# A change to a kernel

A Trainium2 kernel in raw Bass. Each change is traced through the code before it is run; then its result is given, and at the end why.

## The inputs

From the reference program:

~~~python
kernel_name = 'mk_adaln_d1_jaxref_r8_571bf2'
~~~

The reference program's inputs, by name, type and shape:

~~~text
L0_attn_X: float32 [4, 256, 256]
L0_attn_W_in: float32 [768, 256]
L0_attn_b_in: float32 [768]
L0_attn_W_out: float32 [256, 256]
L0_attn_b_out: float32 [256]
L0_ffn_router_w: float32 [8, 256]
L0_ffn_Wg: float32 [8, 704, 256]
L0_ffn_Wu: float32 [8, 704, 256]
L0_ffn_Wd: float32 [8, 256, 704]
L0_c: float32 [4, 256]
L0_wmod: float32 [256, 1536]
~~~

## The kernel

This version passes the check below. Parts that the changes do not touch are left out, as marked.

~~~python
from contextlib import ExitStack
import numpy as np
import concourse.bass as bass
from concourse import mybir
ALU = mybir.AluOpType
ACT = mybir.ActivationFunctionType
AX = mybir.AxisListType
F32 = mybir.dt.float32
U32 = mybir.dt.uint32
I32 = mybir.dt.int32
P = 128
B, S, D = 4, 256, 256
E, F = 8, 704
TOKENS = B * S
TT = TOKENS // P
TB = S // P
DC = D // P
# ... lines 18 to 21 left out
ROW = D + 4
# ... lines 23 to 29 left out
MODS = 6
SHIFT_A, SCALE_A, GATE_A, SHIFT_B, SCALE_B, GATE_B = range(MODS)
# ... lines 32 to 38 left out
C_ID, C_TRI, C_ONE = 0, P, 2 * P
# ... lines 40 to 43 left out
C_COLS = C_TOKEN + 2 * TT
R_C, R_BIN, R_BOUT, R_ROUTER = 0, B * DC, B * DC + 6, B * DC + 8
R_ALL = R_ROUTER + E * DC
T_BOUT = R_BOUT - R_BIN
def shape_constants():
    keep = np.zeros((P, C_COLS), np.float32)
# ... lines 50 to 71 left out
def layer(nc, X, W_in, b_in, W_out, b_out, router_w, Wg, Wu, Wd, cond, wmod,
          keep_d, swap_d, rot_feature_d, rot_token_d, out):
    ctx = ExitStack()
    with ctx:
        def sb(name, cols, dt=F32, parts=P):
            return ctx.enter_context(nc.sbuf_tensor(name, [parts, cols], dt))
# ... lines 78 to 82 left out
        bank = [ctx.enter_context(nc.psum_tensor(f"bank{i}", [P, 512], F32)) for i in range(8)]
# ... lines 84 to 87 left out
        rows1 = sb("rows1", TT * ROW)
        rows2 = sb("rows2", TT * ROW)
        gate_b = sb("gate_b", B * D)
        keep = sb("keep", C_COLS)
# ... lines 92 to 101 left out
        stats = sb("stats", TT * 6)
        mean_var = sb("mean_var", TT * 2)
        var_eps = sb("var_eps", TT)
        rstd = sb("rstd", TT)
        stats2 = sb("stats2", TT * 6)
        mean_var2 = sb("mean_var2", TT * 2)
        var_eps2 = sb("var_eps2", TT)
        rstd2 = sb("rstd2", TT)
        ksq = sb("ksq", TT)
        ksq_max = sb("ksq_max", TT)
# ... lines 112 to 118 stand in the diff
            def take(n):
                at[0] += n
                return buf[:, at[0] - n:at[0]]
# ... lines 122 to 130 stand in the diff
        rot_token = early2(4 * P)
        late1, late2 = under(W1, 6 * W1_EXP), under(W2, 6 * W2_EXP)
        hT = late1(DC * TOKENS)
        mod_b = late1(B * 2 * D)
        wA = late1(2 * DC * D)
        w_outT = late1(DC * D)
        kv = late2(2 * TB * 2 * D)
        rot_feature = late2(2 * S)
        sink = late2(D)
        ksw = late2(D)
# ... lines 141 to 148 stand in the diff
        y_sb = [staged[1][:, D + F + r * D:D + F + (r + 1) * D] for r in range(2)]
        act = staged[2][:, 0:F]
        actT = staged[2][:, F:F + FC * P]
        dest = [sb(f"dest{r}", 1, U32) for r in range(2)]
# ... lines 153 to 161 stand in the diff
        til = sb("til", 24 * E)
        tile_e = sb("tile_e", 24)
        tile_ei = sb("tile_ei", 24, I32)
        slot_i = [sb(f"slot_i{k}", TT, U32) for k in range(2)]
        def v3(ap, a):
            return ap.rearrange("p (a b) -> p a b", a=a)
        def turned(k):
            return keep[:, C_ID:C_ID + P] if k == P else keep[0:k, C_ID:C_ID + k]
# ... lines 170 to 172 left out
        def kv_b(b):
            return kv[:, (b % 2) * TB * 2 * D:(b % 2 + 1) * TB * 2 * D]
        def kv_at(b, t):
            return kv_b(b)[:, t * 2 * D:(t + 1) * 2 * D]
        def kvp_col(b, t, dc):
            return (b * TB + t) * D + dc * P
# ... lines 179 to 187 stand in the diff
        x_in = [sem(f"x_in{b}") for b in range(B)]
        staged_in = [sem(f"staged_in{r}") for r in range(STAGED)]
        xs_in = [sem(f"xs_in{r}") for r in range(4)]
        y_out = [sem(f"y_out{r}") for r in range(2)]
        wmod_in = [sem(f"wmod_in{n}") for n in range(3)]
        part_in = [sem(f"part_in{b}") for b in range(B)]
# ... lines 194 to 201 stand in the diff
        route_last = route_mid + ROUTE_GROUPS
        def by_act(g):
            return g % 2 == 0 or route_first <= g < route_last
        def wait_turned(eng, upto):
            eng.wait_ge(s["turn_act"], sum(by_act(g) for g in range(upto)))
            eng.wait_ge(s["turn_dve"], sum(not by_act(g) for g in range(upto)))
        def wait_out(eng, g):
            n = sum(by_act(h) == by_act(g) for h in range(g + 1))
            eng.wait_ge(s["turn_act" if by_act(g) else "turn_dve"], n)
        def step_groups(k):
            at = FIRST + sum(STEP_GROUPS[:k])
            return range(at, at + STEP_GROUPS[k])
        def matrix_place(e, m):
            return (3 * e + m) % STAGED, (3 * e + m) // STAGED
        def last_group(q):
# ... lines 217 to 227 stand in the diff
        def group_moves(g):
            if g < 3:
                return [(0, 512, P, v3(w_inT, DC)[:, :, 2 * g * P:2 * g * P + 2 * P], DC)]
            if g == 3:
                return [(0, 256, P, v3(w_inT, DC)[:, :, 6 * P:7 * P], DC)]
            if g == 4:
                return [(0, 512, P, w_outT, None)]
            e, k = (g - FIRST) // GROUPS_E, (g - FIRST) % GROUPS_E
# ... lines 236 to 251 left out
        def at_step(k, off):
            b = k - off
            return [b] if 0 <= b < B else []
# ... lines 255 to 263 left out
        def _(sp):
            def load_x(b):
                sp.dma_start(v3(x[:, b * TB * D:(b + 1) * TB * D], TB),
                             X[b].rearrange("(t p) d -> p t d", p=P)).then_inc(x_in[b], 16)
            def load_wmod(n):
                sp.dma_start(v3(wmod_sb, DC)[:, :, 2 * n * D:2 * (n + 1) * D],
                             wmod.rearrange("(c p) n -> p c n", p=P)[:, :, 2 * n * D:2 * (n + 1) * D]
                             ).then_inc(wmod_in[n], 16)
            sp.dma_start(keep[:], keep_d).then_inc(s["const_in"], 16)
            load_wmod(0)
# ... lines 274 to 283 stand in the diff
                load_x(b)
            def load_matrix(q):
                e, m = divmod(q, 3)
                r = q % STAGED
                if q >= STAGED:
                    sp.wait_ge(s["turn_done"], last_group(q - STAGED) + 1)
                if m < 2:
                    W = (Wg, Wu)[m]
                    full = (FC - 1) * P
                    sp.dma_start(v3(staged[r][:, 0:(FC - 1) * D], FC - 1),
                                 W[e, 0:full].rearrange("(c p) d -> p c d", p=P)).then_inc(staged_in[r], 16)
                    sp.dma_start(staged[r][0:F_LAST, (FC - 1) * D:FC * D], W[e, full:F]).then_inc(staged_in[r], 16)
                else:
# ... lines 297 to 303 stand in the diff
            sp.wait_ge(s["modrow_out"], 16)
            for b in range(B):
                sp.dma_start(mod_b[:, b * 2 * D:(b + 1) * 2 * D],
                             modrow_d[b:b + 1, 0:2 * D].to_broadcast([P, 2 * D])).then_inc(s["modb_in"], 16)
                sp.dma_start(gate_b[:, b * D:(b + 1) * D],
                             modrow_d[b:b + 1, 2 * D:3 * D].to_broadcast([P, D])).then_inc(s["gateb_in"], 16)
            sp.wait_ge(s["empty_ok"], 2)
            sp.dma_start(slots_d.rearrange("(j p) n -> p j n", p=P),
                         empty[:].rearrange("p (a n) -> p a n", a=1).to_broadcast([P, SLOT_TILES, ROW])).then_inc(s["empty_out"], 16)
            for q in range(STAGED, 3 * E):
                load_matrix(q)
            sp.wait_ge(s["slots_out"], 16 * 2 * TT)
            sp.wait_ge(s["turn_done"], ALL_GROUPS)
            def load_slots(i, r):
                if not (isinstance(i, int) and i == 0):
                    sp.wait_ge(s["y_ok"], 4 * i + r - 3)
                sp.dma_start(xs[r], slots_d[bass.ds((4 * i + r) * P, P), :]).then_inc(xs_in[r], 16)
# ... lines 321 to 327 left out
            for r in range(2):
                sp.wait_ge(y_out[r], 16 * len(range(r, SLOT_TILES, 2)))
# ... lines 330 to 334 left out
            for b in range(B):
                sp.wait_ge(s["fin_ok"], b + 1)
# ... lines 337 to 340 left out
        def _(pe):
            def turn(g):
# ... lines 343 to 345 left out
                if g < 3:
                    for j in range(2):
                        for dc in range(DC):
                            ec = 2 * g + j
                            mm = pe.transpose(bk[:, (dc * 2 + j) * P:(dc * 2 + j + 1) * P],
                                              w_in_nat[:, ec * D + dc * P:ec * D + (dc + 1) * P], turned(P))
                elif g == 3:
                    for dc in range(DC):
                        mm = pe.matmul(bk[:, dc * P:(dc + 1) * P], w_in_nat[:, dc * P:(dc + 1) * P],
                                       swap[:], start=True, stop=True)
                elif g == 4:
                    for ec in range(DC):
                        for dc in range(DC):
                            mm = pe.transpose(bk[:, dc * D + ec * P:dc * D + (ec + 1) * P],
                                              w_out_nat[:, ec * D + dc * P:ec * D + (dc + 1) * P], turned(P))
                else:
                    e, k = (g - FIRST) // GROUPS_E, (g - FIRST) % GROUPS_E
                    if k < 6:
# ... lines 364 to 367 left out
                        for fc in (2 * n, 2 * n + 1):
                            rows = min(P, F - fc * P)
                            for kc in range(DC):
                                c = kc * PIECES[n] + (fc % 2) * P
                                mm = pe.transpose(bk[:, c:c + rows],
                                                  staged[r][0:rows, fc * D + kc * P:fc * D + (kc + 1) * P],
                                                  turned(rows))
                    else:
# ... lines 376 to 379 left out
                        for fc in (2 * n, 2 * n + 1):
                            rows = min(P, F - fc * P)
                            for hc in range(DC):
                                c = (fc % 2) * D + hc * P
                                mm = pe.transpose(bk[0:rows, c:c + P],
                                                  staged[r][:, hc * F + fc * P:hc * F + fc * P + rows], turned(P))
                mm.then_inc(s["turn_done"], 1)
            def mod_rows(n):
                pe.wait_ge(wmod_in[n], 16)
                for kc in range(DC):
                    mm = pe.matmul(bank[3 + n][0:B, :], condT[:, kc * B:(kc + 1) * B],
# ... lines 391 to 398 stand in the diff
            pe.wait_ge(s["const_in"], 16)
            pe.wait_ge(s["condsrc"], 16)
            pe.transpose(bank[2][:, 0:R_BIN], small_rows[0:R_BIN, :], turned(R_BIN)).then_inc(s["cond_done"], 1)
            pe.wait_ge(s["cond_ok"], 1)
            mod_rows(0)
            pe.wait_ge(s["smallsrc"], 16 * 4)
# ... lines 405 to 411 stand in the diff
                    pe.wait_ge(s["xn_ok"], b + 1)
                    if b:
                        pe.wait_ge(s["hT_ok"], DC * b)
                    else:
                        pe.wait_ge(s["smallT_ok"], 1)
# ... lines 417 to 423 stand in the diff
                    pe.wait_ge(s["small_in"], 16)
                    turn(3)
                    pe.wait_ge(s["modA_ok"], 1)
                    pe.matmul(bank[6][:, 3 * DC * B:3 * DC * B + 1], swap[:], smallT[:, 0:1],
                              start=True, stop=True).then_inc(s["bq_done"], 1)
                    mod_rows(1)
# ... lines 430 to 436 stand in the diff
                    pe.wait_ge(s["q1_ok"], min(k - 1, B))
                    if b:
                        pe.wait_ge(s["asum_ok"], b)
                    for dc in range(DC):
                        for t in range(TB):
                            mm = pe.matmul(bank[6][:, S + dc:S + dc + 1], kvp[:, kvp_col(b, t, dc):kvp_col(b, t, dc) + P],
                                           kinv[:, b * TB + t:b * TB + t + 1],
                                           start=(t == 0), stop=(t == TB - 1))
                    mm.then_inc(s["a_done"], 1)
                for b in at_step(k, 1):
# ... lines 447 to 453 stand in the diff
                            pe.wait_ge(s["kvsb_ok"], TB * (b - 1) + t + 1)
                        for dc in range(DC):
                            col = dc * TOKENS + b * S + t * P
                            mm = pe.matmul(bank[3 + t][:, :], hT[:, col:col + P],
                                           v3(w_inT, DC)[:, dc, D:3 * D], start=(dc == 0), stop=(dc == DC - 1))
                        mm.then_inc(s["kv_done"], 1)
# ... lines 460 to 464 left out
                    for bk, c, w0 in ((5, 0, 0), (5, S, 6 * P), (6, 0, P)):
                        for dc in range(DC):
                            mm = pe.matmul(bank[bk][:, c:c + S], v3(w_inT, DC)[:, dc, w0:w0 + P],
                                           hT[:, dc * TOKENS + b * S:dc * TOKENS + (b + 1) * S],
                                           start=(dc == 0), stop=(dc == DC - 1))
                    mm.then_inc(s["q_done"], 1)
                for b in at_step(k, 4):
# ... lines 472 to 475 left out
                    for ec in range(DC):
                        for dc in range(DC):
                            c = (b % 2) * DC * D + dc * D + ec * P
                            mm = pe.matmul(bank[7][:, ec * S:(ec + 1) * S], wA[:, c:c + P],
                                           qT[:, dc * TOKENS + b * S:dc * TOKENS + (b + 1) * S],
                                           start=(dc == 0), stop=(dc == DC - 1))
                    mm.then_inc(s["y_done"], 1)
                for b in at_step(k, 5):
# ... lines 484 to 488 left out
                    for t in range(TB):
                        for dc in range(DC):
                            mm = pe.transpose(bank[5][:, t * D + dc * P:t * D + (dc + 1) * P],
                                              hT[:, dc * TOKENS + b * S + t * P:dc * TOKENS + b * S + (t + 1) * P],
                                              turned(P))
                    mm.then_inc(s["tz_done"], 1)
                for b in at_step(k, 6):
                    pe.wait_ge(s["h2_ok"], b + 1)
                    if b:
                        pe.wait_ge(s["h2T_ok"], b)
                    for t in range(TB):
                        for dc in range(DC):
                            c = (b * TB + t) * ROW + dc * P
                            mm = pe.transpose(bank[2][:, dc * S + t * P:dc * S + (t + 1) * P],
                                              rows1[:, c:c + P], turned(P))
                    mm.then_inc(s["th_done"], 1)
                for b in at_step(k, 7):
                    pe.wait_ge(s["h2T_ok"], b + 1)
                    for t in range(TB):
                        for dc in range(DC):
                            mm = pe.matmul(bank[3][:, (b * TB + t) * E:(b * TB + t + 1) * E],
                                           h2T[:, dc * S + t * P:dc * S + (t + 1) * P],
                                           smallT_r[:, :, dc], start=(dc == 0), stop=(dc == DC - 1))
                    mm.then_inc(s["r_done"], 1)
                for g in step_groups(k):
# ... lines 514 to 528 stand in the diff
            def turn_slots(i, c):
                pe.wait_ge(xs_in[c % 4], 16 * (i + c // 4) + 16)
                for dc in range(DC):
                    mm = pe.transpose(bank[0][:, dc * P:(dc + 1) * P], xs[c % 4][:, dc * P:(dc + 1) * P], turned(P))
                mm.then_inc(s["xt_done"], 1)
            def gate_up(i, c):
                e = pe.value_load(tile_ei[0:1, bass.ds(4 * i + c, 1)], min_val=0, max_val=E - 1)
                pe.wait_ge(s["slotT_ok"], 4 * i + c + 1)
                for n, w in enumerate(PIECES):
                    for kc in range(DC):
                        mm = pe.matmul(bank[2 + n][:, 0:2 * w], slotT[:, kc * P:(kc + 1) * P],
                                       W1[:, bass.ds(e * W1_EXP + (kc * W1_COLS + 2 * PIECE * n), 2 * w)],
                                       start=(kc == 0), stop=(kc == DC - 1))
                    mm.then_inc(s["gu_done"], 1)
                return e
            def turn_act(i, c):
                pe.wait_ge(s["act_ok"], len(PIECES) * (4 * i + c + 1))
                for fc in range(FC):
                    rows = min(P, F - fc * P)
                    bk, col = (bank[5], fc * P) if fc < 4 else (bank[6], (fc - 4) * P)
                    mm = pe.transpose(bk[0:rows, col:col + P], act[:, fc * P:fc * P + rows], turned(P))
                    if fc == 3:
                        mm.then_inc(s["at_done"], 1)
                mm.then_inc(s["at_done"], 1)
            def down(i, c):
# ... lines 554 to 558 left out
                for fc in range(FC):
                    rows = min(P, F - fc * P)
                    mm = pe.matmul(bank[7][:, 0:D], actT[0:rows, fc * P:(fc + 1) * P],
# ... lines 562 to 566 left out
            pe.wait_ge(s["tile_ok"], 1)
# ... lines 568 to 577 left out
        def _(sc):
            sc.dma_start(small_rows[:], cond.rearrange("b (c p) -> (b c) p", p=P)).then_inc(s["condsrc"], 16)
            r0 = R_BOUT - R_BIN
            r1 = R_ROUTER - R_BIN
            sc.dma_start(rest_rows[0:r0, :], b_in.rearrange("(c p) -> c p", p=P)).then_inc(s["smallsrc"], 16)
            sc.dma_start(rest_rows[r0:r1, :], b_out.rearrange("(c p) -> c p", p=P)).then_inc(s["smallsrc"], 16)
            sc.dma_start(rest_rows[r1:, :], router_w.rearrange("e (c p) -> (e c) p", p=P)).then_inc(s["smallsrc"], 32)
            sc.dma_start(swap[:], swap_d).then_inc(s["small_in"], 16)
            sc.wait_ge(s["cond_done"], 1)
# ... lines 587 to 590 left out
            def turn_out(g):
                sc.wait_ge(s["turn_done"], g + 1)
                evacuate(copy, g).then_inc(s["turn_act"], 1)
            turn_out(0)
            for k in range(STEPS):
                for b in at_step(k, 0):
                    sc.wait_ge(s["t_done"], b + 1)
                    if b == 0:
                        sc.wait_ge(s["modA_ok"], 1)
                    for dc in range(DC):
                        sc.activation(hT[:, dc * TOKENS + b * S:dc * TOKENS + (b + 1) * S],
                                      bank[2][:, dc * S:(dc + 1) * S], ACT.Identity,
# ... lines 603 to 608 stand in the diff
                        sc.wait_ge(s["mod_ok"], 1)
                    for t in range(TB):
                        sc.wait_ge(s["kvsb_ok"], b * TB + t + 1)
                        if b or t:
                            sc.wait_ge(s["ksq_ok"], b * TB + t)
                        sc.activation(sink, kv_at(b, t)[:, 0:D], ACT.Square,
                                      accum_out=ksq[:, b * TB + t:b * TB + t + 1]).then_inc(s["ksq_ok"], 1)
                    sc.wait_ge(s["q_done"], b + 1)
                    sc.activation(qT[:, TOKENS + b * S:TOKENS + (b + 1) * S], bank[6][:, 0:S], ACT.Identity,
                                  bias=smallT[:, 1:2]).then_inc(s["q1_ok"], 1)
                    for dc in range(DC):
                        h = hT[:, dc * TOKENS + b * S:dc * TOKENS + (b + 1) * S]
                        sc.activation(h, h, ACT.Identity, scale=modcol(GATE_A, dc, b),
                                      bias=gate_bias[:, dc * B + b:dc * B + b + 1]).then_inc(s["hg_ok"], 1)
                for b in at_step(k, 6):
# ... lines 624 to 629 stand in the diff
                        sc.wait_ge(s["sub_ok"], 1)
                        sc.activation(rt[1][:], rt[0][:], ACT.Exp).then_inc(s["expo_ok"], 1)
                    if by_act(g):
                        wait_places(sc, g)
                        turn_out(g)
            for g in range(route_mid, ALL_GROUPS):
                if by_act(g):
                    wait_places(sc, g)
                    turn_out(g)
            def slots_out(i, c):
                sc.wait_ge(s["xt_done"], 4 * i + c + 1)
                sc.activation(slotT, bank[0][:, 0:D], ACT.Copy).then_inc(s["slotT_ok"], 1)
            def tile_step(i, c):
                for n, w in enumerate(PIECES):
                    sc.wait_ge(s["gu_done"], len(PIECES) * (4 * i + c) + n + 1)
                    sc.activation(sig[:, n * PIECE:n * PIECE + w], bank[2 + n][:, 0:w], ACT.Silu).then_inc(s["sig_ok"], 1)
                if not (isinstance(i, int) and c == SLOT_TILES - 1):
                    slots_out(i, c + 1)
                sc.wait_ge(s["at_done"], 2 * (4 * i + c) + 2)
                sc.activation(actT[:, 4 * P:5 * P], bank[6][:, 0:P], ACT.Copy)
                sc.activation(actT[0:F_LAST, 5 * P:6 * P], bank[6][0:F_LAST, P:2 * P], ACT.Copy).then_inc(s["actT_a"], 1)
            sc.wait_ge(s["turn_done"], ALL_GROUPS)
            slots_out(0, 0)
            turns(sc, tile_step)
        def bc_mid(ap, n):
            return ap.rearrange("p (a m) -> p a m", a=1).to_broadcast([P, n, ap.shape[1]])
# ... lines 656 to 661 stand in the diff
            ve.tensor_tensor(v3(rt[0][:], TT), v3(lg[:], TT), bc_last(r8[0][:], E), ALU.subtract).then_inc(s["sub_ok"], 1)
            rev = bc_mid(keep[:, C_REV:C_REV + E], TT)
            cur, mx = lg, r8[0]
            for n, sel in ((0, rt[3]), (1, rt[4])):
                if n:
                    link(ve.scalar_tensor_tensor(rt[2][:], rt[3][:], -3.0e38, lg[:], ALU.mult, ALU.add))
                    link(ve.tensor_reduce(r8[1][:], v3(rt[2][:], TT), AX.X, ALU.max))
                    cur, mx = rt[2], r8[1]
                link(ve.tensor_tensor(v3(sel[:], TT), v3(cur[:], TT), bc_last(mx[:], E), ALU.is_equal))
# ... lines 671 to 677 stand in the diff
                link(ve.tensor_tensor(rt[6][:], rt[1][:], sel[:], ALU.mult))
                link(ve.tensor_reduce(r8[3 + n][:], v3(rt[6][:], TT), AX.X, ALU.add))
            link(ve.tensor_tensor(r8[5][:], r8[3][:], r8[4][:], ALU.add))
            link(ve.reciprocal(r8[5][:], r8[5][:]))
            rows = [v3(r[:], TT) for r in (rows1, rows2)]
            ve.wait_ge(s["y_done"], B)
            for n in range(2):
                ve.tensor_tensor(rows[n][:, :, WEIGHT], r8[3 + n][:], r8[5][:], ALU.mult)
                ve.tensor_copy(rows[n][:, :, DEST], keep[:, C_TOKEN + n * TT:C_TOKEN + (n + 1) * TT])
                ve.memset(rows[n][:, :, WEIGHT + 1:ROW], 0.0)
            ve.wait_ge(s["cnt_done"], 1)
# ... lines 689 to 697 left out
            for n, sel in ((0, rt[3]), (1, rt[4])):
                link(ve.tensor_tensor(rt[6][:], rt[7][:], sel[:], ALU.mult))
                link(ve.tensor_reduce(r8[6][:], v3(rt[6][:], TT), AX.X, ALU.add))
                ve.tensor_copy(slot_i[n][:], r8[6][:]).then_inc(s["slots_ok"], 1)
                ve.wait_ge(s["slots_ok"], n + 1)
            link(ve.tensor_tensor(v3(til[:], 24), bc_mid(incl, 24), bc_last(keep[:, C_TILE:C_TILE + 24], E), ALU.is_le))
            link(ve.tensor_reduce(tile_e[:], v3(til[:], 24), AX.X, ALU.add))
            ve.tensor_scalar(tile_ei[:], tile_e[:], float(E - 1), None, ALU.min).then_inc(s["tile_ok"], 1)
        @block.vector
        def _(ve):
            links = [0]
            def link(ins):
                links[0] += 1
                ins.then_inc(s["dchain"], 1)
                ve.wait_ge(s["dchain"], links[0])
            def turn_out(g):
                ve.wait_ge(s["turn_done"], g + 1)
                evacuate(ve.tensor_copy, g).then_inc(s["turn_dve"], 1)
            def norm_stats(b, src, st, mv, ve_, inc_st, inc_ve):
                for t in range(TB):
                    j = b * TB + t
                    ve.bn_stats(st[:, j * 6:(j + 1) * 6], src[:, j * D:(j + 1) * D]).then_inc(s[inc_st], 1)
                for t in range(TB):
                    j = b * TB + t
                    ve.wait_ge(s[inc_st], 2 * b * TB + t + 1)
                    ve.bn_aggr(mv[:, 2 * j:2 * j + 2], st[:, j * 6:(j + 1) * 6]).then_inc(s[inc_st], 1)
                ve.wait_ge(s[inc_st], 2 * (b + 1) * TB)
                ve.tensor_scalar(ve_[:, b * TB:(b + 1) * TB],
                                 mv[:, 2 * b * TB:2 * (b + 1) * TB].rearrange("p (t c) -> p t c", c=2)[:, :, 1],
# ... lines 727 to 749 stand in the diff
                link(ve.tensor_scalar(t1, g, -1.0, None, ALU.mult))
                link(ve.tensor_tensor(t1, t1, g, ALU.max))
                ve.tensor_scalar(t2, g, 0.0, 2.0, ALU.is_ge, ALU.mult)
# ... lines 753 to 770 stand in the diff
            link(guard(ga, gatetmp[:, 0:n8], gatetmp[:, n8:2 * n8]))
            for dc in range(DC):
# ... lines 773 to 789 stand in the diff
                    ve.wait_ge(s["asum_ok"], b + 1)
                    if b >= 2:
                        ve.wait_ge(s["y_done"], b - 1)
                    for dc in range(DC):
                        c = (b % 2) * DC * D + dc * D
                        ve.tensor_scalar(wA[:, c:c + D], w_outT[:, dc * D:(dc + 1) * D],
                                         attn_sum[:, b * DC + dc:b * DC + dc + 1], None, ALU.mult).then_inc(s["wA_ok"], 1)
                for b in at_step(k, 1):
# ... lines 798 to 800 left out
                    for t in range(TB):
                        ve.wait_ge(s["kv_done"], b * TB + t + 1)
                        if b >= 2:
                            ve.wait_ge(s["kvp_ok"], b - 1)
                        ve.tensor_tensor(kv_at(b, t), bank[3 + t][:], bias_kv, ALU.add).then_inc(s["kvsb_ok"], 1)
                    ve.wait_ge(s["q_done"], b + 1)
                    if b:
                        ve.wait_ge(s["qr_ok"], b)
                    ve.scalar_tensor_tensor(qsin, bank[5][:, S:2 * S], bias_q[:, 0:1], rot_feature[:, S:2 * S],
# ... lines 810 to 815 stand in the diff
                    for dc in range(DC):
                        h = hT[:, dc * TOKENS + b * S:dc * TOKENS + (b + 1) * S]
                        ve.scalar_tensor_tensor(h, bank[7][:, dc * S:(dc + 1) * S], modcol(GATE_A, dc, b), h,
                                                ALU.mult, ALU.add).then_inc(s["z_ok"], 1)
                for b in at_step(k, 5):
                    ve.wait_ge(s["tz_done"], b + 1)
                    xb = x[:, b * TB * D:(b + 1) * TB * D]
# ... lines 823 to 842 stand in the diff
                if not by_act(g):
                    wait_places(ve, g)
                    turn_out(g)
            def mult_pieces(i, c):
                for n, w in enumerate(PIECES):
                    ve.wait_ge(s["sig_ok"], len(PIECES) * (4 * i + c) + n + 1)
                    ve.tensor_tensor(act[:, n * PIECE:n * PIECE + w], bank[2 + n][:, w:2 * w],
                                     sig[:, n * PIECE:n * PIECE + w], ALU.mult).then_inc(s["act_ok"], 1)
            def result(i, c, r):
# ... lines 852 to 855 left out
                ve.tensor_scalar(y_sb[r], bank[7][:, 0:D], xs[c % 4][:, WEIGHT:WEIGHT + 1], None,
                                 ALU.mult).then_inc(s["y_ok"], 1)
# ... lines 858 to 866 left out
            for b in range(B):
# ... lines 868 to 872 left out
                ve.tensor_tensor(x[:, cols], part1[:, cols], x[:, cols], ALU.add).then_inc(s["fin_ok"], 1)
        @block.gpsimd
        def _(po):
            po.memset(empty[:], 0.0).then_inc(s["empty_ok"], 1)
            po.wait_ge(s["empty_ok"], 1)
            po.memset(empty[:, DEST:DEST + 1], float(NOWHERE)).then_inc(s["empty_ok"], 1)
            po.wait_ge(s["half_ok"], 1)
            kc_ = [0]
            def klink(ins):
# ... lines 882 to 889 stand in the diff
                for b in at_step(k, 1):
                    if b == 0:
                        po.wait_ge(s["rott_in"], 16)
                    po.wait_ge(s["q0_ok"], 2 * (b + 1))
                    q = qT[:, b * S:(b + 1) * S]
                    po.tensor_tensor(q, q, qsin, ALU.add).then_inc(s["qr_ok"], 1)
                    po.wait_ge(s["kvsb_ok"], TB * (b + 1))
                    kvb = v3(kv_b(b), TB)
# ... lines 898 to 901 left out
                    po.wait_ge(s["ksq_ok"], TB * (b + 1))
                    if b:
                        po.wait_ge(s["kvp_ok"], b)
                    for t in range(TB):
                        kt = kv_at(b, t)[:, 0:P].rearrange("p (i two) -> p i two", two=2)[:, :, ::-1]
                        ins = po.tensor_tensor(ksw[:, t * P:(t + 1) * P].rearrange("p (i two) -> p i two", two=2), kt,
                                               rot_token[:, (2 + t) * P:(3 + t) * P].rearrange("p (i two) -> p i two", two=2),
                                               ALU.mult)
                    klink(ins)
                    klink(po.tensor_tensor(k1, k1, v3(rot_token[:, 0:2 * P], TB), ALU.mult))
                    klink(po.tensor_tensor(k1, k1, kr, ALU.add))
                    po.tensor_tensor(v3(kvp[:, b * TB * D:(b + 1) * TB * D], TB), kvb[:, :, 0:D], kvb[:, :, D:2 * D],
                                     ALU.mult).then_inc(s["kvp_ok"], 1)
                    cols = slice(b * TB, (b + 1) * TB)
# ... lines 916 to 938 stand in the diff
                for t in range(TT):
                    po.indirect_dma_start(slots_d, bass.IndirectOffsetOnAxis(slot_i[n][:, t:t + 1], 0),
                                          rows[:, t * ROW:(t + 1) * ROW], None,
                                          bounds_check=SLOTS - 1, oob_is_err=False).then_inc(s["slots_out"], 16)
            last_part = po.to_reg(2 * TOKENS - 1)
            for j in range(SLOT_TILES):
                r = j % 2
                po.wait_ge(s["y_ok"], j + 1)
# ... lines 947 to 962 left out
~~~

## The check

Each version is built for the chip and then run in the instruction-level simulator with its race detector on. The run must end, and the outputs must be finite and agree with the reference within bounds. A version can fail by a data race, a semaphore race, a deadlock, NaN or inf, wrong values, a read of memory that it has not written, or a refusal by the build. The simulator fills memory that was never written with NaN and refuses most reads of bytes that still belong to an earlier tile.

## Change 1, to the kernel above

~~~diff
--- before.py
+++ after.py
@@ -112,7 +112,8 @@
         kinv = sb("kinv", TT)
         attn_sum = sb("attn_sum", B * DC)
         modrow = sb("modrow", MODS * D, parts=B)
-        modtmp = sb("modtmp", 2 * D, parts=B)
+        scratch = sb("scratch", 2 * D)
+        modtmp = scratch[0:B, :]
         empty = sb("empty", ROW)
         def under(buf, start):
             at = [start]
@@ -122,9 +123,8 @@
             return take
         early1, early2 = under(W1, 4 * W1_EXP), under(W2, 4 * W2_EXP)
         wmod_sb = early1(DC * MODS * D)
-        w_space = wmod_sb
         w_inT = early1(DC * 7 * P)
-        xn = early1(TB * D)
+        xn = [early1(TB * D), wmod_sb[:, 2 * MODS * D - TB * D:]]
         w_in_nat = early2(6 * D)
         w_out_nat = early2(DC * D)
         bias_kv = early2(2 * D)
@@ -141,8 +141,8 @@
         qT = rows2[:, 0:DC * TOKENS]
         kvp = rows1[:, 0:TT * D]
         qsin = sb("qsin", S)[:]
-        xn2 = [w_space[:, k * TB * D:(k + 1) * TB * D] for k in range(2)]
-        h2T = w_space[:, 2 * TB * D:2 * TB * D + DC * S]
+        h2T = kv[:, 0:DC * S]
+        diff = [kv[:, DC * S + t * D:DC * S + (t + 1) * D] for t in range(TB)]
         xs = [staged[0][:, r * ROW:(r + 1) * ROW] for r in range(4)]
         slotT = staged[1][:, 0:D]
         sig = staged[1][:, D:D + F]
@@ -153,9 +153,11 @@
         part1 = W1[:, 0:TT * D]
         part2 = W1[:, TT * D:2 * TT * D]
         NR = TT * E
+        SUM0 = 8 * E
         lg = sb("lg", NR)
         rt = [sb(f"rt{i}", NR) for i in range(8)]
-        chosen = sb("chosen", E + NR)
+        chosen = sb("chosen", NR)
+        tiles_sum = [scratch[:, i * P:(i + 1) * P] for i in range(3)]
         r8 = [sb(f"r8_{i}", TT) for i in range(8)]
         cnt = sb("cnt", 8 * E)
         stp = sb("stp", E * 8)
@@ -179,9 +181,9 @@
         smallT_r = smallT[:, R_ROUTER - R_BIN:R_ALL - R_BIN].rearrange("p (e c) -> p e c", c=DC)
         names = """const_in small_in rotf_in rott_in win_in wout_in bkv_in modrow_out modb_in gateb_in
             empty_ok empty_out half_ok smallsrc small_done smallT_ok cond_ok condsrc cond_done modT_done modrow_done bq_done modA_ok mod_ok dchain
-            modrow_ok turn_done turn_act turn_dve stat_ok veps_ok rstd_ok xn_ok t_done hT_ok kv_done q_done kvsb_ok
+            rowsA_ok row_ga_ok rowsB_ok turn_done turn_act turn_dve stat_ok veps_ok rstd_ok xn_ok t_done hT_ok kv_done q_done kvsb_ok
             ksq_ok kchain kvp_ok kinv_ok q0_ok qr_ok q1_ok hg_ok a_done asum_ok wA_ok y_done z_ok tz_done x2_ok stat2_ok veps2_ok
-            rstd2_ok xn2_ok h2chain h2_ok th_done h2T_ok r_done expo_ok sub_ok sel_ok cnt_done tile_ok slots_ok ids1_ok ids2_ok
+            rstd2_ok diff_ok h2_ok th_done h2T_ok r_done expo_ok sub_ok sel_ok sums_ok cnt_done tile_ok slots_ok ids2_ok
             slots_out gu_done sig_ok act_ok xt_done slotT_ok at_done actT_a actT_v down_done y_ok
             fin_ok finchain out_done""".split()
         s = {n: sem(n) for n in names}
@@ -194,8 +196,8 @@
         FIRST = 5
         GROUPS_E = 9
         STEPS = 11
-        STEP_GROUPS = [0, 1, 2, 2, 2, 4, 5, 5, 4, 2, 6]
-        ROUTE_GROUPS = 12
+        STEP_GROUPS = [0, 1, 2, 2, 2, 4, 6, 6, 6, 5, 3]
+        ROUTE_GROUPS = 10
         ALL_GROUPS = FIRST + GROUPS_E * E
         route_first = FIRST + sum(STEP_GROUPS[:-1])
         route_mid = FIRST + sum(STEP_GROUPS)
@@ -217,11 +219,17 @@
             e, m = divmod(q, 3)
             return FIRST + GROUPS_E * e + (4 + m if m < 2 else 8)
         def wait_places(eng, g):
-            late = [h for h in range(FIRST + GROUPS_E * 4, ALL_GROUPS) if by_act(h) == by_act(g)]
-            if g == late[0]:
-                eng.wait_ge(s["r_done"], B)
-                eng.wait_ge(s["kvp_ok"], B)
-                eng.wait_ge(s["h2_ok"], B)
+            for e in (4, 6):
+                late = [h for h in range(FIRST + GROUPS_E * e, ALL_GROUPS) if by_act(h) == by_act(g)]
+                if g != late[0]:
+                    continue
+                if e == 4:
+                    eng.wait_ge(s["q_done"], B)
+                    eng.wait_ge(s["kvsb_ok"], B * TB)
+                    eng.wait_ge(s["kvp_ok"], B)
+                    eng.wait_ge(s["modrow_done"], 3)
+                else:
+                    eng.wait_ge(s["r_done"], B)
         def w1_col(kc, m, f):
             n, w = f // PIECE, PIECES[f // PIECE]
             return kc * W1_COLS + 2 * PIECE * n + m * w + f % PIECE
@@ -274,10 +282,10 @@
             load_x(0)
             sp.dma_start(v3(w_in_nat, 6), W_in.rearrange("(c p) d -> p c d", p=P)).then_inc(s["win_in"], 16)
             load_wmod(1)
+            load_x(1)
             load_wmod(2)
             sp.dma_start(bias_kv, b_in[D:3 * D].rearrange("(a n) -> a n", a=1).to_broadcast([P, 2 * D])).then_inc(s["bkv_in"], 16)
             sp.dma_start(rot_feature, rot_feature_d).then_inc(s["rotf_in"], 16)
-            load_x(1)
             sp.dma_start(rot_token, rot_token_d).then_inc(s["rott_in"], 16)
             sp.dma_start(v3(w_out_nat, DC), W_out.rearrange("(c p) d -> p c d", p=P)).then_inc(s["wout_in"], 16)
             for b in range(2, B):
@@ -297,7 +305,7 @@
                     sp.dma_start(v3(staged[r][:, 0:DC * F], DC),
                                  Wd[e].rearrange("(c p) f -> p c f", p=P)).then_inc(staged_in[r], 32)
             load_matrix(0)
-            sp.wait_ge(s["modrow_ok"], MODS)
+            sp.wait_ge(s["rowsB_ok"], 4)
             sp.dma_start(modrow_d, modrow[:, SHIFT_B * D:MODS * D]).then_inc(s["modrow_out"], 16)
             for q in range(1, STAGED):
                 load_matrix(q)
@@ -391,8 +399,8 @@
                                    v3(wmod_sb, DC)[:, kc, 2 * n * D:2 * (n + 1) * D],
                                    start=(kc == 0), stop=(kc == DC - 1))
                 mm.then_inc(s["modrow_done"], 1)
-            def turn_mod(m0, m1, rows):
-                pe.wait_ge(s["modrow_ok"], rows)
+            def turn_mod(m0, m1, rows_ok, rows):
+                pe.wait_ge(rows_ok, rows)
                 for c in range(m0 * DC, m1 * DC):
                     mm = pe.transpose(bank[6][:, c * B:(c + 1) * B], modrow[:, c * P:(c + 1) * P], turned(B))
                 mm.then_inc(s["modT_done"], 1)
@@ -405,7 +413,7 @@
             pe.transpose(bank[2][:, R_BIN:R_ALL], rest_rows[:, :], turned(R_ALL - R_BIN)).then_inc(s["small_done"], 1)
             pe.wait_ge(s["win_in"], 16)
             turn(0)
-            turn_mod(SHIFT_A, GATE_A, 2)
+            turn_mod(SHIFT_A, GATE_A, s["rowsA_ok"], 2)
             turn(1)
             for k in range(STEPS):
                 for b in at_step(k, 0):
@@ -417,7 +425,7 @@
                     for t in range(TB):
                         for dc in range(DC):
                             mm = pe.transpose(bank[2][:, dc * S + t * P:dc * S + (t + 1) * P],
-                                              xn[:, t * D + dc * P:t * D + (dc + 1) * P], turned(P))
+                                              xn[b % 2][:, t * D + dc * P:t * D + (dc + 1) * P], turned(P))
                     mm.then_inc(s["t_done"], 1)
                 if k == 0:
                     turn(2)
@@ -430,7 +438,7 @@
                     mod_rows(2)
                     pe.wait_ge(s["wout_in"], 16)
                     turn(4)
-                    turn_mod(GATE_A, SHIFT_B, 3)
+                    turn_mod(GATE_A, SHIFT_B, s["row_ga_ok"], 1)
                 for b in at_step(k, 3):
                     pe.wait_ge(s["kvp_ok"], b + 1)
                     pe.wait_ge(s["kinv_ok"], b + 1)
@@ -447,7 +455,7 @@
                     pe.wait_ge(s["hT_ok"], DC * (b + 1))
                     if b == 0:
                         wait_turned(pe, FIRST)
-                        pe.wait_ge(s["modrow_ok"], MODS)
+                        pe.wait_ge(s["rowsB_ok"], 3)
                         pe.wait_ge(s["mod_ok"], 1)
                     for t in range(TB):
                         if b:
@@ -514,15 +522,12 @@
                     turn(g)
                 if k == STEPS - 1:
                     pe.wait_ge(s["sel_ok"], 1)
-                    pe.matmul(bank[4][:, 0:NR], keep[:, C_TRI:C_TRI + P], chosen[:, E:E + NR], start=True, stop=False)
-                    for d in range(2, TT):
-                        pe.matmul(bank[4][:, d * E:NR], keep[:, C_ONE:C_ONE + P], chosen[:, E:E + (TT - d) * E],
-                                  start=False, stop=False, skip_group_check=True)
-                    pe.matmul(bank[4][:, 0:NR], keep[:, C_ONE:C_ONE + P], chosen[:, 0:NR], start=False,
-                              stop=True)
-                    for t in range(TT):
-                        mm = pe.matmul(bank[7][:, 0:E], keep[:, C_ONE:C_ONE + P], chosen[:, E + t * E:E + (t + 1) * E],
-                                       start=(t == 0), stop=(t == TT - 1))
+                    pe.matmul(bank[4][:, 0:NR], keep[:, C_TRI:C_TRI + P], chosen[:], start=True, stop=False)
+                    pe.wait_ge(s["sums_ok"], 1)
+                    pe.matmul(bank[4][:, 0:NR], keep[:, C_ONE:C_ONE + P],
+                              tiles_sum[2][:, SUM0 - E:SUM0 - E + NR], start=False, stop=True)
+                    mm = pe.matmul(bank[7][:, 0:E], keep[:, C_ONE:C_ONE + P],
+                                   tiles_sum[2][:, SUM0 + NR - E:SUM0 + NR], start=True, stop=True)
                     mm.then_inc(s["cnt_done"], 1)
                     for g in range(route_mid, ALL_GROUPS):
                         turn(g)
@@ -603,6 +608,10 @@
                                       scale=modcol(SCALE_A, dc, b), bias=modcol(SHIFT_A, dc, b)).then_inc(s["hT_ok"], 1)
                 if k == 0:
                     turn_out(2)
+                    for m in (SHIFT_B, SCALE_B, GATE_B):
+                        sc.wait_ge(s["modrow_done"], m // 2 + 1)
+                        sc.activation(modrow[:, m * D:(m + 1) * D], bank[3 + m // 2][0:B, m % 2 * D:(m % 2 + 1) * D],
+                                      ACT.Identity, bias=1.0 if m == SCALE_B else 0.0).then_inc(s["rowsB_ok"], 1)
                     turn_out(4)
                 for b in at_step(k, 1):
                     if b == 0:
@@ -624,6 +633,8 @@
                     sc.wait_ge(s["th_done"], b + 1)
                     if b:
                         sc.wait_ge(s["r_done"], b)
+                    else:
+                        sc.wait_ge(s["kvp_ok"], B - 1)
                     sc.activation(h2T, bank[2][:], ACT.Copy).then_inc(s["h2T_ok"], 1)
                 for g in step_groups(k):
                     if k == STEPS - 1 and g == step_groups(k)[2]:
@@ -656,6 +667,8 @@
         def bc_last(ap, n):
             return ap.rearrange("p (m a) -> p m a", a=1).to_broadcast([P, ap.shape[1], n])
         def routing_choice(ve, link):
+            for i in range(3):
+                ve.memset(tiles_sum[i][:, 0:SUM0], 0.0)
             ve.wait_ge(s["r_done"], B)
             link(ve.tensor_copy(lg[:], bank[3][:, 0:NR]))
             link(ve.tensor_reduce(r8[0][:], v3(lg[:], TT), AX.X, ALU.max))
@@ -671,7 +684,18 @@
                 link(ve.tensor_tensor(v3(sel[:], TT), v3(sel[:], TT), rev, ALU.mult))
                 link(ve.tensor_reduce(r8[2][:], v3(sel[:], TT), AX.X, ALU.max))
                 link(ve.tensor_tensor(v3(sel[:], TT), v3(sel[:], TT), bc_last(r8[2][:], E), ALU.is_equal))
-            ve.tensor_tensor(chosen[:, E:E + NR], rt[3][:], rt[4][:], ALU.add).then_inc(s["sel_ok"], 1)
+            ve.tensor_tensor(chosen[:], rt[3][:], rt[4][:], ALU.add).then_inc(s["sel_ok"], 1)
+            ve.wait_ge(s["sel_ok"], 1)
+            for i, d in enumerate((1, 2, 4)):
+                if i == 0:
+                    link(ve.tensor_copy(tiles_sum[2][:, SUM0:SUM0 + NR], chosen[:]))
+                prev, this = tiles_sum[(i + 2) % 3], tiles_sum[i]
+                ins = ve.tensor_tensor(this[:, SUM0:SUM0 + NR], prev[:, SUM0:SUM0 + NR],
+                                       prev[:, SUM0 - d * E:SUM0 - d * E + NR], ALU.add)
+                if i < 2:
+                    link(ins)
+                else:
+                    ins.then_inc(s["sums_ok"], 1)
         def routing_places(ve, link):
             ve.wait_ge(s["expo_ok"], 1)
             for n, sel in ((0, rt[3]), (1, rt[4])):
@@ -727,23 +751,24 @@
                                  EPS, None, ALU.add).then_inc(s[inc_ve], 1)
             def normed(b):
                 ve.wait_ge(s["rstd_ok"], b + 1)
-                if b:
-                    ve.wait_ge(s["t_done"], b)
+                if b == 1:
+                    ve.wait_ge(s["modrow_done"], 3)
+                if b >= 2:
+                    ve.wait_ge(s["t_done"], b - 1)
                 for t in range(TB):
                     j = b * TB + t
-                    ins = ve.tensor_scalar(xn[:, t * D:(t + 1) * D], x[:, j * D:(j + 1) * D],
+                    ins = ve.tensor_scalar(xn[b % 2][:, t * D:(t + 1) * D], x[:, j * D:(j + 1) * D],
                                            mean_var[:, 2 * j:2 * j + 1], rstd[:, j:j + 1],
                                            ALU.subtract, ALU.mult)
                 ins.then_inc(s["xn_ok"], 1)
             ve.memset(half_neg[:], -0.5).then_inc(s["half_ok"], 1)
-            ve.memset(chosen[:, 0:E], 0.0)
             ve.wait_ge(x_in[0], 16)
             norm_stats(0, x, stats, mean_var, var_eps, "stat_ok", "veps_ok")
             normed(0)
             def mod_row(m, out_row):
                 ve.wait_ge(s["modrow_done"], m // 2 + 1)
                 src = bank[3 + m // 2][0:B, m % 2 * D:(m % 2 + 1) * D]
-                if m in (SCALE_A, SCALE_B):
+                if m == SCALE_A:
                     return ve.tensor_scalar(out_row, src, 1.0, None, ALU.add)
                 return ve.tensor_copy(out_row, src)
             def guard(g, t1, t2):
@@ -753,18 +778,20 @@
                 link(ve.tensor_scalar(t1, t1, GATE_MIN, None, ALU.max))
                 return ve.scalar_tensor_tensor(g, t2, -1.0, t1, ALU.add, ALU.mult)
             for m in (SHIFT_A, SCALE_A):
-                mod_row(m, modrow[:, m * D:(m + 1) * D]).then_inc(s["modrow_ok"], 1)
+                mod_row(m, modrow[:, m * D:(m + 1) * D]).then_inc(s["rowsA_ok"], 1)
             ve.wait_ge(s["small_done"], 1)
             ve.tensor_copy(smallT[:], bank[2][:, R_BIN:R_ALL]).then_inc(s["smallT_ok"], 1)
             n16, n8 = GATE_A * DC * B, DC * B
             ve.wait_ge(s["modT_done"], 1)
             ve.tensor_copy(mod[:, 0:n16], bank[6][:, 0:n16]).then_inc(s["modA_ok"], 1)
             turn_out(1)
+            ve.wait_ge(x_in[1], 16)
+            norm_stats(1, x, stats, mean_var, var_eps, "stat_ok", "veps_ok")
             turn_out(3)
             ve.wait_ge(s["bq_done"], 1)
             link(ve.tensor_copy(bias_q[:], bank[6][:, 3 * DC * B:3 * DC * B + 1]))
-            for m in (GATE_A, SHIFT_B, SCALE_B):
-                mod_row(m, modrow[:, m * D:(m + 1) * D]).then_inc(s["modrow_ok"], 1)
+            mod_row(GATE_A, modrow[:, GATE_A * D:(GATE_A + 1) * D]).then_inc(s["row_ga_ok"], 1)
+            normed(1)
             ve.wait_ge(s["modT_done"], 2)
             ga = mod[:, n16:n16 + n8]
             link(ve.tensor_copy(ga, bank[6][:, n16:n16 + n8]))
@@ -773,17 +800,10 @@
                 ins = ve.tensor_scalar(gate_bias[:, dc * B:(dc + 1) * B], ga[:, dc * B:(dc + 1) * B],
                                        smallT[:, T_BOUT + dc:T_BOUT + dc + 1], None, ALU.mult)
             ins.then_inc(s["mod_ok"], 1)
-            gb = modrow[:, GATE_B * D:MODS * D]
-            link(mod_row(GATE_B, gb))
-            guard(gb, modtmp[:, 0:D], modtmp[:, D:2 * D]).then_inc(s["modrow_ok"], 1)
             for k in range(STEPS):
-                for b in at_step(k, 0):
-                    if b:
+                for b in at_step(k, -1):
+                    if b > 1:
                         normed(b)
-                for b in at_step(k, -1):
-                    if b:
-                        ve.wait_ge(x_in[b], 16)
-                        norm_stats(b, x, stats, mean_var, var_eps, "stat_ok", "veps_ok")
                 for b in at_step(k, 3):
                     ve.wait_ge(s["a_done"], b + 1)
                     ve.tensor_copy(attn_sum[:, b * DC:(b + 1) * DC], bank[6][:, S:S + DC]).then_inc(s["asum_ok"], 1)
@@ -810,6 +830,12 @@
                                             ALU.add, ALU.mult).then_inc(s["q0_ok"], 1)
                     ve.scalar_tensor_tensor(qT[:, b * S:(b + 1) * S], bank[5][:, 0:S], smallT[:, 0:1],
                                             rot_feature[:, 0:S], ALU.add, ALU.mult).then_inc(s["q0_ok"], 1)
+                for b in at_step(k, -2):
+                    ve.wait_ge(x_in[b], 16)
+                    norm_stats(b, x, stats, mean_var, var_eps, "stat_ok", "veps_ok")
+                if k == 1:
+                    ve.wait_ge(s["rowsB_ok"], 3)
+                    guard(modrow[:, GATE_B * D:MODS * D], modtmp[:, 0:D], modtmp[:, D:2 * D]).then_inc(s["rowsB_ok"], 1)
                 for b in at_step(k, 4):
                     ve.wait_ge(s["y_done"], b + 1)
                     ve.wait_ge(s["hg_ok"], DC * (b + 1))
@@ -823,20 +849,28 @@
                     ve.tensor_tensor(xb, bank[5][:], xb, ALU.add).then_inc(s["x2_ok"], 1)
                     ve.wait_ge(s["x2_ok"], b + 1)
                     norm_stats(b, x, stats2, mean_var2, var_eps2, "stat2_ok", "veps2_ok")
+                    if b == 0:
+                        ve.wait_ge(s["modb_in"], 16 * B)
+                        ve.wait_ge(s["kvp_ok"], B - 1)
+                    else:
+                        ve.wait_ge(s["h2_ok"], b)
+                    for t in range(TB):
+                        j = b * TB + t
+                        ve.scalar_tensor_tensor(diff[t], x[:, j * D:(j + 1) * D], mean_var2[:, 2 * j:2 * j + 1],
+                                                mod_b[:, b * 2 * D + D:(b + 1) * 2 * D],
+                                                ALU.subtract, ALU.mult).then_inc(s["diff_ok"], 1)
                 for g in step_groups(k):
                     if not by_act(g):
                         wait_places(ve, g)
                         turn_out(g)
                 for b in at_step(k, 5):
                     ve.wait_ge(s["rstd2_ok"], b + 1)
-                    if b >= 2:
-                        ve.wait_ge(s["h2_ok"], b - 1)
                     for t in range(TB):
                         j = b * TB + t
-                        ins = ve.tensor_scalar(xn2[b % 2][:, t * D:(t + 1) * D], x[:, j * D:(j + 1) * D],
-                                               mean_var2[:, 2 * j:2 * j + 1], rstd2[:, j:j + 1],
-                                               ALU.subtract, ALU.mult)
-                    ins.then_inc(s["xn2_ok"], 1)
+                        ve.wait_ge(s["diff_ok"], j + 1)
+                        ins = ve.scalar_tensor_tensor(rows1[:, j * ROW:j * ROW + D], diff[t], rstd2[:, j:j + 1],
+                                                      mod_b[:, b * 2 * D:b * 2 * D + D], ALU.mult, ALU.add)
+                    ins.then_inc(s["h2_ok"], 1)
             routing_choice(ve, link)
             routing_places(ve, link)
             for g in range(route_last, ALL_GROUPS):
@@ -882,8 +916,8 @@
                 kc_[0] += 1
                 ins.then_inc(s["kchain"], 1)
                 po.wait_ge(s["kchain"], kc_[0])
-            for k in range(-1, STEPS):
-                for b in at_step(k, -1):
+            for k in range(-2, STEPS):
+                for b in at_step(k, -2):
                     po.wait_ge(s["veps_ok"], b + 1)
                     po.tensor_tensor(rstd[:, b * TB:(b + 1) * TB], var_eps[:, b * TB:(b + 1) * TB],
                                      half_neg[:, 0:TB], ALU.pow).then_inc(s["rstd_ok"], 1)
@@ -916,23 +950,19 @@
                     klink(po.tensor_scalar(ksq_max[:, cols], ksq[:, cols], TINY, None, ALU.max))
                     po.tensor_tensor(kinv[:, cols], ksq_max[:, cols], half_neg[:, 0:TB], ALU.pow).then_inc(s["kinv_ok"], 1)
                 for b in at_step(k, 5):
-                    if b == 0:
-                        po.wait_ge(s["modb_in"], 16 * B)
                     po.wait_ge(s["veps2_ok"], b + 1)
                     po.tensor_tensor(rstd2[:, b * TB:(b + 1) * TB], var_eps2[:, b * TB:(b + 1) * TB],
                                      half_neg[:, 0:TB], ALU.pow).then_inc(s["rstd2_ok"], 1)
-                    po.wait_ge(s["xn2_ok"], b + 1)
-                    xn_b = v3(xn2[b % 2], TB)
-                    sc_b = bc_mid(mod_b[:, b * 2 * D + D:(b + 1) * 2 * D], TB)
-                    sh_b = bc_mid(mod_b[:, b * 2 * D:b * 2 * D + D], TB)
-                    klink(po.tensor_tensor(xn_b, xn_b, sc_b, ALU.mult))
-                    rb = rows1[:, b * TB * ROW:(b + 1) * TB * ROW].rearrange("p (t r) -> p t r", t=TB)[:, :, 0:D]
-                    po.tensor_tensor(rb, xn_b, sh_b, ALU.add).then_inc(s["h2_ok"], 1)
-            po.wait_ge(s["y_done"], B)
+                for b in at_step(k, 8):
+                    po.wait_ge(s["y_done"], B)
+                    po.wait_ge(s["h2_ok"], b + 1)
+                    r1, r2 = (v3(r[:], TT)[:, b * TB:(b + 1) * TB, 0:D] for r in (rows1, rows2))
+                    po.tensor_scalar(r2, r1, 1.0, 0.0, ALU.mult, ALU.add).then_inc(s["ids2_ok"], 1)
+            b = B - 1
             po.wait_ge(s["h2_ok"], B)
-            r1, r2 = (v3(r[:], TT)[:, :, 0:D] for r in (rows1, rows2))
+            r1, r2 = (v3(r[:], TT)[:, b * TB:(b + 1) * TB, 0:D] for r in (rows1, rows2))
             po.tensor_scalar(r2, r1, 1.0, 0.0, ALU.mult, ALU.add).then_inc(s["ids2_ok"], 1)
-            po.wait_ge(s["ids2_ok"], 1)
+            po.wait_ge(s["ids2_ok"], B)
             po.wait_ge(s["empty_out"], 16)
             for n, rows in enumerate((rows1, rows2)):
                 po.wait_ge(s["slots_ok"], n + 1)
~~~

### Trace

1. Hunks in order.
- `scratch` is [128, 512]; `modtmp` becomes its rows 0:4.
- `xn` becomes two buffers, the second being the tail of `wmod_sb`.
- `h2T` and `diff` move into `kv`; `xn2` goes.
- `chosen` loses its pad; `tiles_sum` is three 128-column pieces of `scratch`.
- Semaphores `rowsA_ok`, `row_ga_ok`, `rowsB_ok`, `diff_ok`, `sums_ok` replace `modrow_ok`, `xn2_ok`, `h2chain`, `ids1_ok`.
- `STEP_GROUPS`, `ROUTE_GROUPS` and `wait_places` change; `load_x(1)` moves earlier.
- PE: new row waits and shorter count matmuls (banks 4, 7). ACT: three modulation rows from banks 4 and 5, plus a `kvp_ok` wait before `h2T`.
- DVE: prefix sums, earlier `norm_stats` and `normed`, later guard, second norm. Pool: statistics one step earlier, copies of rows at step 8.

2. `xn[1]` is columns 2560:3072 of `wmod_sb`. With kc = 1 based at 1536 this is offset 1024:1536, the n = 2 weights. `normed(1)` waits `modrow_done` 3, after `mod_rows(2)` has read them. `normed(2)` waits `t_done` 1 for `xn[0]`, and `normed(3)` waits `t_done` 2 for `xn[1]`. The slots close.

3. Can the startup lock? DVE runs `norm_stats(1)`, `turn_out(3)`, GATE_A, then `normed(1)`. Pool at k = -1 waits `veps_ok` 2 and gives `rstd_ok` 2. PE runs turn(3), bq, mod_rows(1), mod_rows(2), turn(4), then waits `row_ga_ok` 1, which DVE gives before `normed(1)`. ACT waits `modrow_done` 3, reached without turn_out(4). At k = 0 DVE computes statistics 2 and Pool waits `veps_ok` 3. At k = 1 Pool waits `veps_ok` 4; DVE reaches statistics 3 after its b = 0 q work, where `if b:` skips `qr_ok`. At k = 2 `normed(3)` finds `rstd_ok` 4 coming. There is no cycle.

4. `rowsB_ok`: ACT adds 3, and DVE adds the fourth only after waiting for 3. PE's wait for 3 therefore has one meaning, and SP's wait for 4 includes the guard. SP waits before loading matrix 1, while the guard sits at k = 1 and needs no such matrix. The GATE_B rows are written by ACT before the guard reads them. SCALE_B gets `bias=1.0` on Identity, which equals the old add.

5. Is bank 4 shared by two engines? DVE's `mod_row(GATE_A, ...)` reads `bank[4][0:B, 0:256]` after `modrow_done` 2. ACT reads `bank[4][0:B, 256:512]` for SHIFT_B after the same value. Nothing printed orders them. Both are reads, of disjoint columns. The Trainium skill's PSUM page says that ScalarE and VectorE reads of one bank and quadrant at once do collide on silicon. PE does not write bank 4 again until `rowsB_ok` 3 and `mod_ok`, so no write joins in. No value can change in a plain memory-race sense; the exposure remains if the detector counts overlapping reads of a bank.

6. `kv` reuse: `kv_b(2)` is columns 0:1024, and `h2T` and `diff` occupy exactly those. `kvp_ok` 3 follows Pool's reads of batch 2, which follow `ksq_ok` 6 from ACT. DVE and ACT both wait `kvp_ok` B-1 = 3. Batch 3 sits in 1024:2048. Later `diff` writes wait `h2_ok` b, and `h2T` waits `r_done` b. `diff_ok` reaches j+1 with each tile, so the reads are covered.

7. `rows1` now takes h2 from DVE while `kvp` aliases columns 0:2048. At k = 5, h2 for b = 0 writes 0:516, touching kvp batches 0 and 1. DVE has already waited `a_done` 3 in the same step. At k = 6 it writes 520:1036, with `a_done` 4. At k = 8 all are done. The pow result arrives by `rstd2_ok`, and `mod_b` by `modb_in` 64, waited once at b = 0. The algebra (x-mean)*scale*rstd+shift matches the old form.

8. Pool copies: k = 8, 9, 10 give b = 0, 1, 2 and the tail gives b = 3, so `ids2_ok` reaches 4. All stand behind Pool's wait for `y_done` 4, so `qT` under `rows2` is dead. DVE's weight and token columns 256:260 are disjoint from the copied 0:256.

9. Prefix sums: SUM0 = 64, NR = 64. Shifts 8, 16, 32 start reads at 56, 48, 32, all zeroed. Pieces go 2 to 0, 0 to 1, 1 to 2, with links between them. After the third, tile t holds the sum through t. Reading from 56 gives tile 0 zero and tile 7 the sum through 6; columns 120:128 give the total. This equals the old counts. PE waits `sums_ok` for piece 2 and `sel_ok` for `chosen`. The earlier guard on `scratch` finished through `rowsB_ok` 4, SP, `modb_in`, DVE. The memsets precede many linked VectorE instructions, and that queue is strict FIFO.

10. Groups: the sum of `STEP_GROUPS` is 37, so route_first = 39, route_mid = 42, route_last = 52. `step_groups(10)[2]` is 41, on ACT, so the exponential is issued once. Expert 4 begins at 41: ACT's first is 41, DVE's is 53. Its `q_done` 4 covers `w_inT` and, by PE order, `xn`; `kvsb_ok` 8 covers `bias_kv`; `kvp_ok` 4 covers `rot_token`; `modrow_done` 3 covers the weights. Expert 6 begins at 59: DVE 59, ACT 60, both waiting `r_done` 4, which follows the last h2, `h2T`, wA and hT reads. PE's routing wait `sel_ok` comes after group 41, and ACT's wait `sub_ok` needs only `r_done`, so this also moves.

11. Space: `scratch` adds no bytes over the old `modtmp`, because a 4-row tensor already reserved its columns on all partitions; `chosen` shrinks. All new operands are legal: Pool touches no PSUM, and the new VectorE inputs all start at partition 0.

12. Every memory hazard traced is ordered. The riskiest new data access is the placement of `h2T` and `diff` in `kv`, closed by `kvp_ok` B-1. The remaining doubt is the unordered pair of bank 4 reads in step 5, which would be a bank conflict if reads alone count. Since neither read meets a write, the forecast leans to a pass, with that conflict as the likeliest failure.

Verdict before the run: it passes the check (chance of passing: 66 in 100).

### Result

The version failed with a data race.

~~~text
PsumBankConflict: PSUM bank conflict (core 0): Activation READ(bank4) and the earlier DVE READ(bank4) both use PSUM bank 4, partitions 0-31, and nothing orders them: the earlier instruction is DVE instruction #21 and engine Activation is only synchronized with DVE instructions through #13.
Prior Instruction I-2116 : DVE TensorCopy wait:S[modrow_done]>=2 out=[dt.float32@modrow_set+512:[[1536, 4], [1, 256]]] in=[dt.float32@bank4_set:[[512, 4], [1, 256]]]  update:S[row_ga_ok]++1
Current Instruction I-1763 : ACT Activation wait:S[modrow_done]>=2 out=[dt.float32@modrow_set+768:[[1536, 4], [1, 256]]] in=[dt.float32@bank4_set+256:[[512, 4], [1, 256]], 0, 1, 0] func=ActivationFunctionType.Identity  update:S[rowsB_ok]++1
~~~

## Trying a fix

Step 5 found this pair: DVE #21, TensorCopy of GATE_A, and ACT I-1763, the SHIFT_B Activation, both follow only `modrow_done` 2 and read bank 4, partitions 0-31; Activation knows DVE only through #13. Before its three rows, ACT needs a wait on the copy's own `row_ga_ok`.

~~~diff
--- before.py
+++ after.py
@@ -609,4 +609,5 @@
                 if k == 0:
                     turn_out(2)
+                    sc.wait_ge(s["row_ga_ok"], 1)
                     for m in (SHIFT_B, SCALE_B, GATE_B):
                         sc.wait_ge(s["modrow_done"], m // 2 + 1)
~~~

`row_ga_ok` rises once, when DVE's copy completes, so the wait orders both bank 4 reads. ACT has already issued `turn_out(2)`. DVE reaches the copy through `x_in[1]`, turn(3) and `bq_done`, none of which needs the three ACT rows or `turn_out(4)`, so no cycle is seen. Bank 5 has no DVE reader then. The remaining risk is a later fault that this early stop hid, in the `kv` reuse, the routing sums or the expert places; the traced orders hold there. Chance of passing: 82 in 100.

The patched version passed the check.

The pass confirms that the added wait orders the two reads and that no deadlock or further fault shows in the check; the patched version was not run on a chip. The lines that open `turn` are left out, so the printed code does not show all that `turn(3)` waits for; that no cycle arises there rests on the pass. The patch cures the fault. It gives up the freedom of ACT's SHIFT_B read to go before DVE's copy, which stands behind `norm_stats(1)` and `turn_out(3)`. The reverse order, DVE waiting for `rowsB_ok` 1 before the copy, is another place to mend; no run tested it.

## Why change 1 failed

By the Trainium skill's PSUM page, reads by ScalarE and VectorE collide per bank and quadrant, whichever columns they touch. Before the change DVE read both halves in its one queue through `mod_row`. The change moved the SHIFT_B read to ACT and left the GATE_A read on DVE, with only PE's `modrow_done` 2 before both. On a chip, overlapping reads were measured to raise `PSUM_COLLISION` and mostly give wrong data. This kernel on a chip: not run.

The trace in hindsight. Step 5 found the exact pair and the missing order, then played it down: "No value can change in a plain memory-race sense". Step 12 repeated it: "Since neither read meets a write, the forecast leans to a pass". Step 5 had itself cited the rule that such reads collide on silicon, so the failure followed from the code before the run.

Step 2 holds: 2560 less 1536 is 1024, and 1024:1536 is exactly the n = 2 slice that `mod_rows(2)` reads.

Step 9 holds: the linked instructions between the `tiles_sum` memsets and their reads order them. The queue order that it also names would not do so alone: the Trainium skill's VectorE page says that it does not make a same-engine read-after-write safe.

To carry over. When a change moves one of several PSUM evacuations to another engine, check every bank that two engines now access: any two accesses by different engines to one bank and 32-partition quadrant, reads of disjoint columns included, need an order between them, and a common wait on a third engine gives none.
